# A change to a kernel

A Trainium2 kernel in raw Bass for eight cores. Each change is traced through the code before it is run; then its result is given, and at the end why.

## The inputs

From the reference program:

~~~python
kernel_name = 'mk_conv_preact_d2_conv_nchw8_758457'
_drawn_inputs = setup_inputs
def setup_inputs(seed: int = 0):
    np.random.seed(seed)
    _w = jnp.asarray
    def _rec_inputs():
        import jax
        import jax.numpy as jnp
        _gk = jax.random.key(seed)
        x = 1.508e-05 + 1 * jax.random.normal(jax.random.fold_in(_gk, 1), (8, 8, 1024, 1024), jnp.float32)
        return x
    x = _rec_inputs()
    def _L0_conv_setup():
        import jax, jax.numpy as jnp
        from jax import lax
        import numpy as np
        K = 13
        SIGMA = 6.0
        C = 8
        PAD = K // 2
        def _scipy_gaussian_kernel_2d(kernel_size: int, sigma: float) -> np.ndarray:
            radius = int(4.0 * sigma + 0.5)
            x = np.arange(-radius, radius + 1, dtype=np.float64)
            g1d = np.exp(-0.5 / (sigma * sigma) * x * x)
            g1d /= g1d.sum()
            delta = np.zeros(kernel_size, dtype=np.float64)
            delta[kernel_size // 2] = 1.0
            padded = np.pad(delta, radius, mode='symmetric')
            k1d = np.convolve(padded, g1d, mode='valid')
            k2d = np.outer(k1d, k1d)
            return k2d.astype(np.float32)
        key = jax.random.key(seed)
        x = jax.random.normal(key, (8, C, 1024, 1024), dtype=jnp.float32)
        k2d = _scipy_gaussian_kernel_2d(K, SIGMA)
        w = jnp.tile(jnp.asarray(k2d)[None, None], (C, 1, 1, 1))
        return {'x': x, 'w': w}
    _L0_conv_all = _L0_conv_setup()
    _L0_conv_in = {k: v for k, v in _L0_conv_all.items() if k in ('w', )}
    del _L0_conv_all
    def _L1_conv_setup():
        import jax, jax.numpy as jnp
        import numpy as np
        from jax import lax
        TEMPERATURE = 1.0
        def binarize(w, temperature=TEMPERATURE):
            replace = jnp.clip(w, -1.0, 1.0)
            mean = jnp.mean(jnp.abs(w), axis=(-1, -2, -3), keepdims=True)
            binary = jnp.sign(jnp.clip(w / max(temperature, 0.0), -1.0, 1.0))
            return (lax.stop_gradient(binary - replace) + replace) * mean
        key = jax.random.key(seed)
        k1, k2, k3 = jax.random.split(key, 3)
        x = jax.random.normal(k1, (16, 8, 1024, 1024), dtype=jnp.float32)
        weight = jax.random.normal(k2, (8, 8, 3, 3), dtype=jnp.float32)
        bias = jax.random.normal(k3, (8,), dtype=jnp.float32)
        return {'x': x, 'weight': weight, 'bias': bias}
    _L1_conv_all = _L1_conv_setup()
    _L1_conv_in = {k: v for k, v in _L1_conv_all.items() if k in ('weight', 'bias', )}
    del _L1_conv_all
    return {
        "x": x,
        "L0_conv_w": _L0_conv_in["w"],
        "L1_conv_weight": _L1_conv_in["weight"],
        "L1_conv_bias": _L1_conv_in["bias"],
    }
def setup_inputs(seed=0):
    import zlib
    import numpy as np
    out = dict(_drawn_inputs(seed))
    spreads = {}
    factors = {'L0_conv_w': 24.349}
    for name, (base, spread) in spreads.items():
        noise = np.random.default_rng([zlib.crc32(name.encode()), seed]).standard_normal(out[name].shape)
        drawn = base * np.exp(spread * noise) if base else spread * noise
        out[name] = jnp.asarray(drawn.astype(out[name].dtype))
    for name, factor in factors.items():
        out[name] = (out[name] * factor).astype(out[name].dtype)
    return out
~~~

## The kernel

This version passes the check below. Parts that the changes do not touch are left out, as marked.

~~~python
CORES, C, H, W = 8, 8, 1024, 1024
NCH = C
GROUP_CH = 2
NG = NCH // GROUP_CH
P = 128
K0, PAD0 = 13, 6
RB, CB = 16, 8
A_OUT, J_OUT = H // RB, W // CB
J_IN = J_OUT + 2
CH = CB // 2
P_HALF = RB * CH
SUB = 3
TRIPLES = A_OUT // SUB
A_IN = A_OUT + 1
PARTS = 4
SUM, ALT, BELOW, ABOVE = range(PARTS)
BLK_W = 3 * P
NB = 2 * BLK_W
TAP_SPLIT = (RB - PAD0) * CB
NW = PARTS * BLK_W
XCOLS = A_IN * J_IN
EDGE = (H * W - (A_IN - 2) * RB * (J_IN - 3) * CB) // P
P_T = 8
A_T = SUB * P_T
TILES = -(-TRIPLES // P_T)
CHUNKS = NCH * TILES
GROUP_CHUNKS = GROUP_CH * TILES
STEPS = PARTS * TILES
PIECES = 2 * TILES
PIECE_ROWS = [A_T // 2 * n for n in range(PIECES - 1)]
PIECE_ROWS += [(PIECE_ROWS[-1] + A_IN) // 2, A_IN]
PX = P_T * J_IN
PY = P_T * J_OUT
ROW_ORDER = (1, 2, 0)
NBN = 16
UNIT_STEPS = (1, 2, 3, 2) * 4
WEIGHT_STEP = (8, 5)
RING = 6
LEAD = PARTS
SIGNS_CHUNK = CHUNKS - GROUP_CHUNKS
GSCALE = 16.0
WSCALE = 1024.0
EPS = 1e-5
WIN, STEP = 16, 14
NWIN = (H - WIN) // STEP + 1
UNITS = -(-NWIN // 2)
UN = 8
FIRST_PIECES = ((slice(0, 1), slice(0, CB // 2)), (slice(0, 1), slice(CB // 2, CB)), (slice(1, 2), slice(0, CB)))
def build(nc, xb, edge, band, w0, centre, bias0, band1, band1_edge, w1, bias1, gmask, y1, y2):
    from contextlib import ExitStack
    from concourse import mybir
    F32, F16 = mybir.dt.float32, mybir.dt.float16
    ALU, ACT, AX = mybir.AluOpType, mybir.ActivationFunctionType, mybir.AxisListType
    def after(engine, signal, count):
        if count > 0:
            engine.wait_ge(signal, count)
    with ExitStack() as ctx:
        def sb(name, shape, dt=F32):
            return ctx.enter_context(nc.sbuf_tensor(name, shape, dt))
        def sem(name):
            return ctx.enter_context(nc.semaphore(name))
        acc = ctx.enter_context(nc.psum_tensor("acc", [P, 8, 512], F32))
        xs = [sb(f"x{s}", [P, XCOLS]) for s in range(3)]
        xv = [x[:].rearrange("p (a j) -> p a j", a=A_IN) for x in xs]
        mixed = sb("mixed", [P, 2 * PX])
        halves = sb("halves", [P, RING * 2 * PX], F16)
        hi = [halves[:, (2 * r) * PX:(2 * r + 1) * PX] for r in range(RING)]
        lo = [halves[:, (2 * r + 1) * PX:(2 * r + 2) * PX] for r in range(RING)]
        sides = sb("sides", [P, RING * PX], F16)
        side = [sides[:, r * PX:(r + 1) * PX] for r in range(RING)]
        half_sum, half_alt = sb("half_sum", [P, PY]), sb("half_alt", [P, PY])
        square_buf = sb("square_buf", [P, 2 * PY], F16)
        yst = sb("yst", [P, 2 * SUB * PY])
        bandf = sb("bandf", [P, NB])
        weights = [sb(f"weights{s}", [P, 2 * NW], F16) for s in range(2)]
        whi = [w[:, 0:NW] for w in weights]
        wlo = [w[:, NW:] for w in weights]
        both = [w[:].rearrange("p (h n) -> p h n", h=2) for w in weights]
        ctr = sb("ctr", [P, 2 * P])
        edge_buf = sb("edge_buf", [P, 2 * GROUP_CH * EDGE])
        edges = [edge_buf[:, s * GROUP_CH * EDGE:(s + 1) * GROUP_CH * EDGE] for s in range(2)]
        w0_first, w0_rest = [t.rearrange("p (c k) -> p c k", k=K0 * K0) for t in (
            half_sum[:, 0:GROUP_CH * K0 * K0], yst[:, 0:(NCH - GROUP_CH) * K0 * K0])]
        xbn = sb("xbn", [P, (2 * NBN + 1) * 6])
        mv, wmax, bias_c = sb("mv", [P, 2]), sb("wmax", [P, C]), sb("bias_c", [P, NCH])
        average = sb("average", [P, P])
        act_gate = sb("act_gate", [P, 1])
        vpart, dev, var, root, rroot, twice, rsig, sigma, total = [
            sb(n, [P, 1]) for n in ("vpart", "dev", "var", "root", "rroot", "twice", "rsig", "sigma",
                                    "total")]
        mean, unmean, unmean2 = [sb(n, [P, NG]) for n in ("mean", "unmean", "unmean2")]
        gain = [sb(f"gain{s}", [P, 1]) for s in range(2)]
        wgain = [sb(f"wgain{s}", [P, 1]) for s in range(2)]
        unscale, half_scale, half_unscale, level, unlevel = [
            sb(n, [P, NCH]) for n in ("unscale", "half_scale", "half_unscale", "level", "unlevel")]
        ysum, ysq = sb("ysum", [P, SUB * CHUNKS]), sb("ysq", [P, SUB * CHUNKS])
        last_sum = sb("last_sum", [P, NCH])
        UC = 2 * W
        JP = J_OUT + 2
# ... lines 100 to 111 left out
        mask = sb("mask", [P, NG])
        part_sums = sb("part_sums", [P, 2 * NCH])
        own, own_sums, moments = sb("own", [P, NCH]), sb("own_sums", [P, 2 * NCH]), sb("moments", [P, 2])
        sel = sb("sel", [P, NG])
        mean_x, mean_y, vr, rt, rrt, tw, rs, gain_y, shift_n = [
            sb(n, [P, 1]) for n in ("mean_x", "mean_y", "vr", "rt", "rrt", "tw", "rs", "gain_y", "shift_n")]
        piece_loaded = [[sem(f"piece_loaded{s}_{n}") for n in range(PIECES)] for s in range(3)]
        edge_loaded = [sem(f"edge_loaded{s}") for s in range(2)]
        band_loaded = sem("band_loaded")
        const_loaded, w0_first_loaded, w0_rest_loaded = [
            sem(n) for n in ("const_loaded", "w0_first_loaded", "w0_rest_loaded")]
        signs_loaded = sem("signs_loaded")
        average_ready, act_gate_ready = sem("average_ready"), sem("act_gate_ready")
        wmax_ready, dve_step = sem("wmax_ready"), sem("dve_step")
        part_mean_ready, mean_summed, mean_ready = sem("part_mean_ready"), sem("mean_summed"), sem("mean_ready")
        part_var_ready, var_summed = sem("part_var_ready"), sem("var_summed")
        var_ready, root_ready, gain_ready = sem("var_ready"), sem("root_ready"), sem("gain_ready")
        wgain_ready, centre_added, whi_ready, wlo_ready, weights_ready = (
            sem("wgain_ready"), sem("centre_added"), sem("whi_ready"), sem("wlo_ready"), sem("weights_ready"))
        mixed_ready, centred, last_centred, last_row_ready = (
            sem("mixed_ready"), sem("centred"), sem("last_centred"), sem("last_row_ready"))
        hi_ready, lo_ready = sem("hi_ready"), sem("lo_ready")
        side_ready = [sem(f"side_ready{r}") for r in range(RING)]
        part_done, half_sum_ready, half_alt_ready, shared_ready, rows_ready, squared = (
            sem("part_done"), sem("half_sum_ready"), sem("half_alt_ready"), sem("shared_ready"), sem("rows_ready"),
            sem("squared"))
        y_stored = [sem(f"y_stored{s}") for s in range(2)]
        yin_loaded = [sem(f"yin_loaded{s}") for s in range(UN)]
        signs_ready, sums_ready, sums_done = sem("signs_ready"), sem("sums_ready"), sem("sums_done")
        vr_ready, rt_ready, tables_ready = sem("vr_ready"), sem("rt_ready"), sem("tables_ready")
        u_norm_ready, u_hi_ready, u_lo_ready = sem("u_norm_ready"), sem("u_hi_ready"), sem("u_lo_ready")
        first_hi_ready, first_lo_ready, first_split_ready = (
            sem("first_hi_ready"), sem("first_lo_ready"), sem("first_split_ready"))
        u_split_ready, u_conv_done = sem("u_split_ready"), sem("u_conv_done")
        added = [sem(f"added{s}") for s in range(UN)]
        stored = [sem(f"stored{s}") for s in range(4)]
        def has_last_row(n):
            return n % TILES == TILES - 1
        def triples(n, part):
            q = min(P_T, TRIPLES - P_T * (n % TILES))
            return q + 1 if part in (BELOW, ABOVE) and has_last_row(n) else q
        def part_rows(t, q):
            return t.rearrange("p (a j) -> p a j", j=J_IN)[:, 0:q, :]
        def part_source(n, part):
            q = triples(n, part)
            if part in (SUM, ALT):
                return part_rows(mixed[:, part * PX:(part + 1) * PX], q)
            return x_rows(n, 1 if part == BELOW else 0, q)
        def x_rows(n, d, q):
            a = A_T * (n % TILES) + d
            return xv[n // TILES % 3][:, a:a + SUB * (q - 1) + 1:SUB, :]
        def y_rows(n, i, q):
            s = n % 2
            tile = yst[:, s * SUB * PY:(s + 1) * SUB * PY].rearrange("p (a j) -> p a j", j=J_OUT)
            return tile[:, i:i + SUB * (q - 1) + 1:SUB, :]
        def middle_rows(t, q):
            return t[:, 0:q * J_OUT].rearrange("p (a j) -> p a j", j=J_OUT)
        def sums(part, q):
            banks = acc[:, 2 * part:2 * part + 2, :].rearrange("p b (a j) -> p (b a) j", j=J_OUT)
            return banks[:, 0:q, :]
# ... lines 172 to 174 left out
        def stats_chunk(n):
            return n % GROUP_CHUNKS == GROUP_CHUNKS - 2 and n // GROUP_CHUNKS + 1 < NG
        def own_triples(n, i):
            return len(range(A_T * (n % TILES) + i, min(A_T * (n % TILES + 1), A_OUT), SUB))
        def piece_of(k, n):
            return piece_loaded[k % 3][n], 16 * (k // 3 + 1)
        def tile_stored(n):
            return y_stored[n % 2], 16 * (n // 2 + 1)
        def windows(u):
            return range(min(2, NWIN - 2 * u))
        def unit_added(u):
            return added[u % UN], u // UN + 1
        def unit_stored(u):
            twice = (u % 4 == 0) + (u == UNITS - 1)
            return stored[u % 4], 16 * (u // 4 + 1 + twice)
        block = ctx.enter_context(nc.Block())
        @block.sync
        def _(sp):
            def load_piece(k, n):
                cols = slice(PIECE_ROWS[n] * J_IN, PIECE_ROWS[n + 1] * J_IN)
                sp.dma_start(xs[k % 3][:, cols], xb[k, :, cols]).then_inc(piece_loaded[k % 3][n], 16)
            def load_w0(dst, k0, k1, loaded):
                sp.dma_start(dst, w0[k0:k1].partition_broadcast(P)).then_inc(loaded, 16)
            def load_band(k):
                after(sp, wlo_ready, k)
                sp.dma_start(bandf[:], band[k]).then_inc(band_loaded, 16)
            def load_edge(g):
                sp.dma_start(edges[g % 2], edge[g]).then_inc(edge_loaded[g % 2], 16)
            def stack_side(m):
                r = m % RING
                sp.wait_ge(hi_ready, m + 1)
                sp.dma_start(side[r][0:P_HALF], hi[r][0:P_HALF]).then_inc(side_ready[r], 16)
                sp.wait_ge(lo_ready, m + 1)
                sp.dma_start(side[r][P_HALF:P], lo[r][0:P_HALF]).then_inc(side_ready[r], 16)
            def store_tile(n):
                k, t = divmod(n, TILES)
                s, q = n % 2, RB * A_T * t
                a = min(A_T, A_OUT - A_T * t)
                tile = yst[:, s * SUB * PY:s * SUB * PY + a * J_OUT]
                sp.wait_ge(rows_ready, SUB * (n + 1))
                rows = y1[k:k + 1, q:q + RB * a, :].rearrange("k (a r) w -> (k r) a w", r=RB)
                rows = rows.rearrange("r a (c j) -> r c a j", c=CB)
                rows = rows.rearrange("r c a j -> (r c) a j")
                sp.dma_start(rows, tile.rearrange("p (a j) -> p a j", a=a)).then_inc(y_stored[s], 16)
            def load_unit(u):
                s = u % UN
                if u >= UN:
                    sp.wait_ge(*unit_added(u - UN))
                for w in windows(u):
                    q = STEP * (2 * u + w)
                    sp.dma_start(yin[s][:, w * W:(w + 1) * W],
                                 y1[:, q:q + WIN, :].rearrange("c q w -> q c w")).then_inc(yin_loaded[s], 16)
            def store_unit(u):
# ... lines 228 to 237 left out
                else:
                    for half in range(2):
                        cols = slice(half * W // 2, (half + 1) * W // 2)
                        sp.wait_ge(added[u % UN], u // UN + 1 + half)
                        sp.dma_start(y2[q:H, :, cols].rearrange("r c e -> (r c) e"),
                                     out[C:P, cols]).then_inc(stored[u % 4], 16)
            for n in range(PIECES):
                load_piece(0, n)
# ... lines 246 to 249 left out
            load_band(0)
            sp.dma_start(ctr[:], centre).then_inc(const_loaded, 16)
            sp.dma_start(bias_c[:], bias0).then_inc(const_loaded, 16)
            load_w0(w0_rest, GROUP_CH, NCH, w0_rest_loaded)
            for n in range(PIECES - LEAD):
                load_piece(2, n)
            LEAD_U = 6
            FIRST_UNITS = [PARTS * CHUNKS - back for back in (6, 5, 3, 2)]
            for m in range(-LEAD, PARTS * CHUNKS):
# ... lines 259 to 262 left out
                if m in FIRST_UNITS:
                    sp.wait_ge(*tile_stored(CHUNKS - TILES))
                    load_unit(FIRST_UNITS.index(m))
                if ahead < CHUNKS:
# ... lines 267 to 293 left out
            for s in range(4):
                sp.wait_ge(*unit_stored(UNITS - 4 + (s - UNITS) % 4))
        @block.gpsimd
        def _(pool):
            def mix(n, part):
                q = triples(n, ALT)
                one, two = {SUM: (1, 2), ALT: (2, 1), BELOW: (3, 1), ABOVE: (0, 2)}[part]
                if part == SUM:
                    k, t = divmod(n, TILES)
                    for i in range(2 * t, min(2 * t + 3, PIECES)):
                        pool.wait_ge(*piece_of(k, i))
                if part in (SUM, ALT):
                    after(pool, lo_ready, PARTS * (n - 1) + part + 1)
                else:
                    pool.wait_ge(mixed_ready, PARTS * n + part)
                nc.gpsimd.tensor_tensor(part_source(n, part)[:, 0:q, :], x_rows(n, one, q), x_rows(n, two, q),
                                        ALU.add if part == SUM else ALU.subtract).then_inc(mixed_ready, 1)
            def add_halves(n):
                q = triples(n, ALT)
                total = middle_rows(half_alt, q)
                pool.wait_ge(half_alt_ready, n + 1)
                nc.gpsimd.tensor_tensor(total, total, middle_rows(half_sum, q), ALU.add).then_inc(shared_ready, 1)
            nc.gpsimd.memset(average[:], 1.0 / P).then_inc(average_ready, 1)
            for n in range(CHUNKS):
                mix(n, SUM)
                mix(n, ALT)
                if n % GROUP_CHUNKS == 0:
                    pool.wait_ge(part_mean_ready, n // GROUP_CHUNKS + 1)
                mix(n, BELOW)
                if n >= 2:
                    add_halves(n - 2)
                mix(n, ABOVE)
            add_halves(CHUNKS - 2)
            add_halves(CHUNKS - 1)
        @block.tensor
        def _(pe):
            def average_means(g):
                pe.wait_ge(part_mean_ready, g + 1)
                nc.tensor.matmul(mean_of_all, average[:], mv[:, 0:1], start=True, stop=True).then_inc(mean_summed, 1)
            def average_vars(g):
                pe.wait_ge(part_var_ready, g + 1)
                nc.tensor.matmul(var_of_all, average[:], vpart[:], start=True, stop=True).then_inc(var_summed, 1)
            pe.wait_ge(average_ready, 1)
            average_means(0)
            average_vars(0)
            for m in range(PARTS * CHUNKS):
                n, part = divmod(m, PARTS)
                k, r, q = n // TILES, m % RING, triples(n, part)
                if stats_chunk(n) and part == ALT:
                    pe.wait_ge(rows_ready, SUB * (n - 1) + BELOW)
                    average_means(n // GROUP_CHUNKS + 1)
                if stats_chunk(n) and part == BELOW:
                    pe.wait_ge(rows_ready, SUB * n)
                    average_vars(n // GROUP_CHUNKS + 1)
                if part == SUM:
                    after(pe, half_sum_ready, n)
                    pe.wait_ge(weights_ready, 2 * k + 1)
                elif part == ALT:
                    after(pe, half_alt_ready, n)
                    after(pe, rows_ready, SUB * (n - 1) + 1 if n >= 1 else 0)
                    pe.wait_ge(weights_ready, 2 * k + 2)
                elif n >= 1:
                    pe.wait_ge(rows_ready, SUB * (n - 1) + part)
# ... lines 357 to 428 left out
        def _(act):
            def take_root(g):
                act.wait_ge(var_ready, g + 1)
                nc.scalar.activation(root[:], var[:], ACT.Sqrt).then_inc(root_ready, 1)
            def centre_sum(n):
                g = n // GROUP_CHUNKS
                act.wait_ge(mixed_ready, PARTS * n + SUM + 1)
                act.wait_ge(mean_ready, g + 1)
                src = part_source(n, SUM)
                nc.scalar.activation(src, src, ACT.Identity, bias=unmean2[:, g:g + 1]).then_inc(centred, 1)
            def centre_last_rows(n):
                k, g = n // TILES, n // GROUP_CHUNKS
                rows = xv[k % 3][:, A_IN - 2:A_IN, :]
                nc.scalar.activation(rows, rows, ACT.Identity, bias=unmean[:, g:g + 1]).then_inc(last_centred, 1)
                act.wait_ge(last_centred, k + 1)
            def high_part(m):
# ... lines 445 to 454 left out
                nc.scalar.activation(part_rows(hi[m % RING], triples(n, part)), part_source(n, part), ACT.Identity,
                                     scale=gain[g % 2][:]).then_inc(hi_ready, 1)
            def copy_half_sum(n):
                k, q = n // TILES, triples(n, SUM)
                act.wait_ge(part_done, PARTS * n + SUM + 1)
                if n >= 1:
                    act.wait_ge(shared_ready, n)
                    act.wait_ge(rows_ready, SUB * (n - 1) + 1)
                nc.scalar.activation(middle_rows(half_sum, q), sums(SUM, q), ACT.Identity, bias=level[:, k:k + 1],
                                     scale=half_scale[:, k:k + 1]).then_inc(half_sum_ready, 1)
            def copy_half_alt(n):
                k, q = n // TILES, triples(n, ALT)
                act.wait_ge(part_done, PARTS * n + ALT + 1)
                after(act, rows_ready, SUB * n)
                nc.scalar.activation(middle_rows(half_alt, q), sums(ALT, q), ACT.Identity,
                                     scale=half_scale[:, k:k + 1]).then_inc(half_alt_ready, 1)
            def finish_last_row(n):
                k, q = n // TILES, triples(n, ABOVE)
                act.wait_ge(part_done, PARTS * n + ABOVE + 1)
                act.wait_ge(rows_ready, SUB * n + 1)
                nc.scalar.activation(y_rows(n, 0, q)[:, q - 1, :], sums(ABOVE, q)[:, q - 1, :], ACT.Identity,
                                     bias=level[:, k:k + 1], scale=unscale[:, k:k + 1],
                                     accum_out=last_sum[:, k:k + 1]).then_inc(last_row_ready, 1)
            def square_rows(n, i):
                k, q, done = n // TILES, own_triples(n, i), SUB * n + ROW_ORDER.index(i)
                junk = square_buf[:, done % 2 * PY:done % 2 * PY + q * J_OUT].rearrange("p (a j) -> p a j", j=J_OUT)
                act.wait_ge(rows_ready, done + 1)
                after(act, squared, done - 1)
                nc.scalar.activation(junk, y_rows(n, i, q), ACT.Square, bias=unlevel[:, k:k + 1],
                                     accum_out=ysq[:, done:done + 1]).then_inc(squared, 1)
            def high_weights(k):
                act.wait_ge(wgain_ready, k + 1)
                act.wait_ge(centre_added, k + 1)
                after(act, part_done, STEPS * (k - 1))
                nc.scalar.activation(whi[k % 2][:, NB:], bandf[:], ACT.Identity,
                                     scale=wgain[k % 2][:]).then_inc(whi_ready, 1)
            act.wait_ge(act_gate_ready, 1)
            nc.scalar.activation(act_gate[:], act_gate[:], ACT.Sqrt)
            take_root(0)
            centre_sum(0)
            high_part(0)
            high_weights(0)
            for m in range(1, LEAD):
                high_part(m)
            for n in range(CHUNKS):
                k, t = divmod(n, TILES)
                g, tile = divmod(n, GROUP_CHUNKS)
                for part in range(PARTS):
                    m = PARTS * n + part
                    if m + LEAD < PARTS * CHUNKS:
                        if part == SUM:
                            centre_sum(n + 1)
                        high_part(m + LEAD)
                    if part == ALT:
                        copy_half_sum(n)
                        if n >= 1:
                            square_rows(n - 1, 2)
                    if part == BELOW:
                        copy_half_alt(n)
                        if n >= 1:
                            square_rows(n - 1, 0)
                    if k + 1 < NCH and m % STEPS == WEIGHT_STEP[(k + 1) % GROUP_CH] + 1:
                        high_weights(k + 1)
                    if part == SUM and n >= 1:
                        square_rows(n - 1, 1)
                        if has_last_row(n - 1):
                            finish_last_row(n - 1)
                    if part == BELOW and tile == GROUP_CHUNKS - 2 and g + 1 < NG:
                        take_root(g + 1)
            square_rows(CHUNKS - 1, 1)
            square_rows(CHUNKS - 1, 2)
            finish_last_row(CHUNKS - 1)
            square_rows(CHUNKS - 1, 0)
            def split_unit(u):
                v = u % UN
                nw = len(windows(u))
                act.wait_ge(yin_loaded[v], 32 * (u // UN) + 16 * nw)
                if u == 2:
                    act.wait_ge(first_lo_ready, 3)
                else:
                    act.wait_ge(u_lo_ready, u - 2)
                nc.scalar.activation(u_nrm[u % 2][:, 0:nw * W], yin[v][:, 0:nw * W], ACT.Identity, bias=shift_n[:],
                                     scale=gain_y[:]).then_inc(u_norm_ready, 1)
                if u >= 4:
                    act.wait_ge(*unit_added(u - 4))
                act.wait_ge(u_norm_ready, u - 1)
                nc.scalar.activation(u_parts[u % 4][:, 0:nw, 0, :, 1:1 + J_OUT],
                                     u_nrm[u % 2].rearrange("p (w c j) -> p w c j", w=2, c=CB)[:, 0:nw],
                                     ACT.Identity).then_inc(u_hi_ready, 1)
            def first_high(u, ws, cs, ready):
                dst = u_parts[u][:, ws, 0, cs, 1:1 + J_OUT]
                src = yin[u].rearrange("p (w c j) -> p w c j", c=CB, j=J_OUT)[:, ws, cs]
                nc.scalar.activation(dst, src, ACT.Identity, bias=shift_n[:], scale=gain_y[:]).then_inc(ready, 1)
            def window_borders(u, w, lows, ready):
                dst = u_parts[u][:, w]
                act.wait_ge(first_lo_ready, lows)
                nc.scalar.activation(dst[:, :, CB - 1, 0:1], dst[:, :, 0, 1:2], ACT.Identity)
                nc.scalar.activation(dst[:, :, 0, J_OUT + 1:J_OUT + 2],
                                     dst[:, :, CB - 1, J_OUT:J_OUT + 1], ACT.Identity).then_inc(ready, 1)
            def borders(u):
                dst = u_parts[u % 4][:, 0:len(windows(u))]
                act.wait_ge(u_lo_ready, u)
                nc.scalar.activation(dst[:, :, :, CB - 1, 0:1], dst[:, :, :, 0, 1:2], ACT.Identity)
                nc.scalar.activation(dst[:, :, :, 0, J_OUT + 1:J_OUT + 2],
                                     dst[:, :, :, CB - 1, J_OUT:J_OUT + 1], ACT.Identity).then_inc(u_split_ready, 1)
            act.wait_ge(vr_ready, 1)
            nc.scalar.activation(rt[:], vr[:], ACT.Sqrt, scale=-1.0).then_inc(rt_ready, 1)
            act.wait_ge(tables_ready, 1)
            act.wait_ge(yin_loaded[0], 32)
# ... lines 564 to 574 left out
        def _(dve):
            steps = [0]
            def link(ins):
                steps[0] += 1
                ins.then_inc(dve_step, 1)
                dve.wait_ge(dve_step, steps[0])
            def x_stats(g, start, stop):
                for unit in range(start, stop):
                    c, n = divmod(unit, NBN)
                    k = GROUP_CH * g + c
                    a0, a1 = 1 + 4 * n, min(1 + 4 * (n + 1), A_IN - 1)
                    for i in range(PIECES):
                        if (a0 if n else 0) <= PIECE_ROWS[i] < a1:
                            dve.wait_ge(*piece_of(k, i))
                    last = nc.vector.bn_stats(xbn[:, unit * 6:(unit + 1) * 6], xv[k % 3][:, a0:a1, 1:J_IN - 2])
                    if unit == GROUP_CH * NBN - 1:
                        link(last)
            def edge_stats(g):
                dve.wait_ge(edge_loaded[g % 2], 16 * (g // 2 + 1))
                nc.vector.bn_stats(xbn[:, 2 * NBN * 6:], edges[g % 2])
            def x_mean_parts(g):
                nc.vector.bn_aggr(mv[:], xbn[:]).then_inc(part_mean_ready, 1)
            def x_var_parts(g):
                dve.wait_ge(mean_summed, g + 1)
                link(nc.vector.tensor_tensor(dev[:], mean_of_all, mv[:, 0:1], ALU.subtract))
                nc.vector.tensor_scalar(vpart[:], dev[:], dev[:], mv[:, 1:2], ALU.mult,
                                        ALU.add).then_inc(part_var_ready, 1)
                nc.vector.tensor_scalar(unmean2[:, g:g + 1], mean_of_all, -2.0, None, ALU.mult)
                nc.vector.tensor_scalar(unmean[:, g:g + 1], mean_of_all, -1.0, None, ALU.mult)
                nc.vector.tensor_scalar(mean[:, g:g + 1], mean_of_all, 1.0, None, ALU.mult).then_inc(mean_ready, 1)
                dve.wait_ge(mean_ready, g + 1)
            def x_gain(g):
                dve.wait_ge(var_summed, g + 1)
                nc.vector.tensor_scalar(var[:], var_of_all, 1.0, EPS, ALU.mult, ALU.add).then_inc(var_ready, 1)
                dve.wait_ge(root_ready, g + 1)
                link(nc.vector.reciprocal(rroot[:], root[:]))
                link(nc.vector.tensor_scalar(twice[:], var[:], rroot[:], root[:], ALU.mult, ALU.add))
                nc.vector.tensor_scalar(sigma[:], twice[:], 0.5, None, ALU.mult)
                link(nc.vector.reciprocal(rsig[:], twice[:]))
                nc.vector.tensor_scalar(gain[g % 2][:], rsig[:], 2.0 * GSCALE, None, ALU.mult).then_inc(gain_ready, 1)
                dve.wait_ge(gain_ready, g + 1)
            def largest_weight(src, k0, k1, loaded):
                dve.wait_ge(loaded, 16)
                nc.vector.tensor_reduce(wmax[:, k0:k1], src, AX.X, ALU.max,
                                        apply_absolute_value=True).then_inc(wmax_ready, 1)
            def weight_scale(k):
                g = k // GROUP_CH
                link(nc.vector.tensor_scalar(total[:], wmax[:, k:k + 1], sigma[:], 1.0 / WSCALE, ALU.add, ALU.mult))
                nc.vector.reciprocal(wgain[k % 2][:], total[:]).then_inc(wgain_ready, 1)
                nc.vector.tensor_scalar(level[:, k:k + 1], mean[:, g:g + 1], bias_c[:, k:k + 1], None, ALU.add)
                for scale, factor in ((unscale, 1.0), (half_scale, 0.5), (half_unscale, -0.5)):
                    nc.vector.tensor_scalar(scale[:, k:k + 1], total[:], factor / GSCALE, None, ALU.mult)
                nc.vector.tensor_scalar(unlevel[:, k:k + 1], mean[:, g:g + 1], bias_c[:, k:k + 1], -1.0,
                                        ALU.add, ALU.mult)
                dve.wait_ge(wgain_ready, k + 1)
            def add_centre(k):
                dve.wait_ge(band_loaded, 16 * (k + 1))
                bands = bandf[:].rearrange("p (t b o) -> p t b o", t=2, b=3)
                taps = ctr[:].rearrange("p (b o) -> p b o", b=2)
                for part, cols in ((ABOVE, slice(0, TAP_SPLIT)), (BELOW, slice(TAP_SPLIT, P))):
                    f = bands[:, part - BELOW, 0:2, cols]
                    last = nc.vector.scalar_tensor_tensor(out=f, in0=taps[:, :, cols], scalar=sigma[:], in1=f,
                                                          op0=ALU.mult, op1=ALU.add)
                last.then_inc(centre_added, 1)
            def low_weights(k):
                dve.wait_ge(whi_ready, k + 1)
                nc.vector.scalar_tensor_tensor(out=wlo[k % 2][:, NB:], in0=bandf[:], scalar=wgain[k % 2][:],
                                               in1=whi[k % 2][:, NB:], op0=ALU.mult,
                                               op1=ALU.subtract).then_inc(wlo_ready, 1)
            def mix_weights(k):
                dve.wait_ge(wlo_ready, k + 1)
                for part, op in ((SUM, ALU.add), (ALT, ALU.subtract)):
                    t0, t1, out = [both[k % 2][:, :, i * BLK_W:(i + 1) * BLK_W] for i in (ABOVE, BELOW, part)]
                    nc.vector.tensor_tensor(out, t0, t1, op).then_inc(weights_ready, 1)
            def low_half(m):
                n, part = divmod(m, PARTS)
                g, q = n // GROUP_CHUNKS, triples(n, part)
                dve.wait_ge(hi_ready, m + 1)
                nc.vector.scalar_tensor_tensor(out=part_rows(lo[m % RING], q), in0=part_source(n, part),
                                               scalar=gain[g % 2][:], in1=part_rows(hi[m % RING], q), op0=ALU.mult,
                                               op1=ALU.subtract).then_inc(lo_ready, 1)
            def finish_rows(n, i, part, scale, rest):
                k, q, done = n // TILES, triples(n, ALT), SUB * n + ROW_ORDER.index(i)
                dve.wait_ge(part_done, PARTS * n + part + 1)
                nc.vector.scalar_tensor_tensor(out=y_rows(n, i, q), in0=sums(part, q), scalar=scale[:, k:k + 1],
                                               in1=middle_rows(rest, q), op0=ALU.mult, op1=ALU.add,
                                               accum_out=ysum[:, done:done + 1]).then_inc(rows_ready, 1)
            def finish_middle(n):
                dve.wait_ge(half_alt_ready, n + 1)
                if n >= 2:
                    dve.wait_ge(squared, SUB * (n - 1))
                    dve.wait_ge(*tile_stored(n - 2))
                finish_rows(n, 1, ALT, half_unscale, half_sum)
            def finish_outer(n, i, part):
                dve.wait_ge(shared_ready, n + 1)
                if part == ABOVE and has_last_row(n):
                    dve.wait_ge(last_row_ready, n // TILES + 1)
                finish_rows(n, i, part, unscale, half_alt)
            def prepare_signs():
                dve.wait_ge(signs_loaded, 16 * 5)
                for raw, plus in ((b1f, pos), (edge1[:], edge_pos[:])):
                    link(nc.vector.tensor_scalar(plus, raw, 0.0, None, ALU.is_gt))
                    link(nc.vector.tensor_scalar(raw, raw, 0.0, None, ALU.is_lt))
                nc.vector.tensor_tensor(edge_pos[:], edge_pos[:], edge1[:], ALU.subtract)
                link(nc.vector.tensor_tensor(sign[:], pos, b1f, ALU.subtract))
                rows = sign[:].rearrange("p (t r c) -> p t r c", t=3, r=WIN)[:, :, 0:WIN:WIN - 1, :]
                nc.vector.tensor_tensor(rows, rows, edge_pos[:].rearrange("p (t r c) -> p t r c", t=3, r=2), ALU.add)
                link(nc.vector.tensor_reduce(wabs[:], w1s[:], AX.X, ALU.add, apply_absolute_value=True))
                nc.vector.tensor_scalar(oscale[:], wabs[:], 1.0 / (C * 9 * GSCALE), None, ALU.mult).then_inc(signs_ready, 1)
            def own_group():
                for c in range(GROUP_CH):
                    nc.vector.tensor_scalar(own[:, c::GROUP_CH], mask[:], float(P) / (GROUP_CH * H * W), None, ALU.mult)
                link(nc.vector.tensor_tensor(sel[:], mean[:], mask[:], ALU.mult))
                link(nc.vector.tensor_reduce(mean_x[:], sel[:], AX.X, ALU.add))
                link(nc.vector.tensor_tensor(mean_x[:], mean_x[:], bias_p[:], ALU.add))
            def tables():
# ... lines 691 to 697 left out
                nc.vector.tensor_reduce(part_sums[:, NCH:], ysq[:].rearrange("p (k t) -> p k t", k=NCH), AX.X,
                                        ALU.add).then_inc(sums_ready, 1)
                dve.wait_ge(sums_done, 1)
                for half in range(2):
# ... lines 702 to 705 left out
                link(nc.vector.scalar_tensor_tensor(out=vr[:], in0=moments[:, 0:1], scalar=moments[:, 0:1],
                                                    in1=moments[:, 1:2], op0=ALU.mult, op1=ALU.subtract))
                nc.vector.tensor_scalar(vr[:], vr[:], 0.0, -EPS, ALU.min, ALU.add).then_inc(vr_ready, 1)
                nc.vector.tensor_scalar(mean_y[:], moments[:, 0:1], mean_x[:], None, ALU.add)
                dve.wait_ge(rt_ready, 1)
# ... lines 711 to 715 left out
                nc.vector.tensor_scalar(shift_n[:], mean_y[:], rs[:], 2.0 * GSCALE, ALU.mult,
                                        ALU.mult).then_inc(tables_ready, 1)
            def low_windows(u, ws, cs, ready):
                src = u_nrm[u % 2].rearrange("p (w c j) -> p w c j", w=2, c=CB)[:, ws, cs]
                dst = u_parts[u % 4]
                nc.vector.tensor_tensor(dst[:, ws, 1, cs, 1:1 + J_OUT], src, dst[:, ws, 0, cs, 1:1 + J_OUT],
                                        ALU.subtract).then_inc(ready, 1)
            def normalise_windows(u, ws):
                cols = slice(ws.start * W, ws.stop * W)
                link(nc.vector.tensor_scalar(u_nrm[u][:, cols], yin[u][:, cols], gain_y[:], shift_n[:],
                                             ALU.mult, ALU.add))
            def u_low_half(u):
                dve.wait_ge(u_hi_ready, u)
                low_windows(u, slice(0, len(windows(u))), slice(0, CB), u_lo_ready)
            def add_banks(u, b0, b1):
                cols = slice(b0 * W // 2, b1 * W // 2)
                bank = 4 * (u % 2)
                nc.vector.scalar_tensor_tensor(
                    out=yout[u % 4][:, cols], in0=acc[:, bank + b0:bank + b1, :].rearrange("p b e -> p (b e)"),
                    scalar=oscale[:], in1=yin[u % UN][:, cols], op0=ALU.mult, op1=ALU.add).then_inc(added[u % UN], 1)
            nc.vector.memset(act_gate[:], 1.0).then_inc(act_gate_ready, 1)
            x_stats(0, 0, NBN)
            edge_stats(0)
            x_stats(0, NBN, GROUP_CH * NBN)
            x_mean_parts(0)
            x_var_parts(0)
            largest_weight(w0_first, 0, GROUP_CH, w0_first_loaded)
            x_gain(0)
            dve.wait_ge(wmax_ready, 1)
            dve.wait_ge(const_loaded, 16 * 2)
            weight_scale(0)
            add_centre(0)
            low_half(0)
            low_weights(0)
            mix_weights(0)
            for m in range(1, LEAD):
                if m == BELOW:
                    largest_weight(w0_rest, GROUP_CH, NCH, w0_rest_loaded)
                    dve.wait_ge(wmax_ready, 2)
                low_half(m)
            for n in range(CHUNKS):
                k, t = divmod(n, TILES)
                g, tile = divmod(n, GROUP_CHUNKS)
                for part in range(PARTS):
                    m = PARTS * n + part
                    if part == SUM and n >= 1:
                        finish_outer(n - 1, 2, BELOW)
                    if part == ALT and n >= 1:
                        finish_outer(n - 1, 0, ABOVE)
                    if part == ABOVE:
                        finish_middle(n)
                    if m + LEAD < PARTS * CHUNKS:
                        low_half(m + LEAD)
                    if g + 1 < NG:
                        step = PARTS * tile + part
                        if step < len(UNIT_STEPS):
                            if step == PARTS * TILES - 1:
                                edge_stats(g + 1)
                            x_stats(g + 1, sum(UNIT_STEPS[:step]), sum(UNIT_STEPS[:step + 1]))
                        if tile == GROUP_CHUNKS - 2:
                            if part == SUM:
                                x_mean_parts(g + 1)
                            if part == ALT:
                                x_var_parts(g + 1)
                            if part == BELOW:
                                x_gain(g + 1)
                    if k + 1 < NCH:
                        if m % STEPS == WEIGHT_STEP[(k + 1) % GROUP_CH]:
                            weight_scale(k + 1)
                            add_centre(k + 1)
                        if m % STEPS == WEIGHT_STEP[(k + 1) % GROUP_CH] + 1:
                            low_weights(k + 1)
                            mix_weights(k + 1)
                    if (n, part) == (SIGNS_CHUNK + 1, SUM):
                        prepare_signs()
                    if (n, part) == (SIGNS_CHUNK + 2, SUM):
                        own_group()
            finish_outer(CHUNKS - 1, 2, BELOW)
            finish_outer(CHUNKS - 1, 0, ABOVE)
            tables()
            dve.wait_ge(tables_ready, 1)
            dve.wait_ge(yin_loaded[0], 32)
            for n, (ws, cs) in enumerate(FIRST_PIECES):
                if cs.start == 0:
                    normalise_windows(0, ws)
                dve.wait_ge(first_hi_ready, n + 1)
                low_windows(0, ws, cs, first_lo_ready)
            dve.wait_ge(yin_loaded[1], 32)
            normalise_windows(1, slice(0, 2))
            u_low_half(1)
            for n in (CHUNKS - 2, CHUNKS - 1):
# ... lines 807 to 819 left out
def layouts(x, w0, w1, bias):
# ... lines 821 to 830 left out
    half, r, c4, part, bj, ro, co = np.meshgrid(*[np.arange(n) for n in (2, RB, CH, 2, 3, RB, CB)], indexing="ij")
# ... lines 832 to 848 left out
    return {
        "xb": blocks.reshape(CORES, NCH, P, XCOLS), "edge": edge.reshape(CORES, NG, P, GROUP_CH * EDGE),
        "band": band, "w0": w0.reshape(C, K0 * K0), "centre": centre,
        "bias0": np.tile(bias, (P, 1)), "band1": band1.reshape(P, 3 * P), "band1_edge": band1_edge.reshape(P, 3 * 2 * C),
        "w1": np.tile(w1.reshape(C, C * 9), (WIN, 1)), "bias1": np.tile(bias.reshape(C, 1), (WIN, 1)),
        "gmask": gmask,
    }
def kernel(x, L0_conv_w, L1_conv_weight, L1_conv_bias):
# ... lines 857 to 864 left out
    for name, a in laid.items():
# ... lines 866 to 868 left out
        args.append(nc.dram_tensor("in_" + name, one.shape, mybir.dt.from_np(one.dtype), kind="ExternalInput").ap())
    F32 = mybir.dt.float32
    y1 = nc.dram_tensor("y1", (C, H, W), F32, kind="Internal").ap()
    y2 = nc.dram_tensor("y2", (H, C, W), F32, kind="ExternalOutput").ap()
# ... lines 873 to 877 left out
~~~

## The check

Each version is built for the chip and then run in the instruction-level simulator with its race detector on. The run must end, and the outputs must be finite and agree with the reference within bounds. A version can fail by a data race, a semaphore race, a deadlock, NaN or inf, wrong values, a read of memory that it has not written, or a refusal by the build. The simulator fills memory that was never written with NaN and refuses most reads of bytes that still belong to an earlier tile.

## Change 1, to the kernel above

~~~diff
--- before.py
+++ after.py
@@ -34,7 +34,7 @@
 ROW_ORDER = (1, 2, 0)
 NBN = 16
 UNIT_STEPS = (1, 2, 3, 2) * 4
-WEIGHT_STEP = (8, 5)
+WEIGHT_STEP = (7, 5)
 RING = 6
 LEAD = PARTS
 SIGNS_CHUNK = CHUNKS - GROUP_CHUNKS
@@ -76,7 +76,7 @@
         whi = [w[:, 0:NW] for w in weights]
         wlo = [w[:, NW:] for w in weights]
         both = [w[:].rearrange("p (h n) -> p h n", h=2) for w in weights]
-        ctr = sb("ctr", [P, 2 * P])
+        ctr, sigma_taps = sb("ctr", [P, 2 * P]), sb("sigma_taps", [P, 2 * P])
         edge_buf = sb("edge_buf", [P, 2 * GROUP_CH * EDGE])
         edges = [edge_buf[:, s * GROUP_CH * EDGE:(s + 1) * GROUP_CH * EDGE] for s in range(2)]
         w0_first, w0_rest = [t.rearrange("p (c k) -> p c k", k=K0 * K0) for t in (
@@ -128,6 +128,7 @@
         var_ready, root_ready, gain_ready = sem("var_ready"), sem("root_ready"), sem("gain_ready")
         wgain_ready, centre_added, whi_ready, wlo_ready, weights_ready = (
             sem("wgain_ready"), sem("centre_added"), sem("whi_ready"), sem("wlo_ready"), sem("weights_ready"))
+        taps_ready, band_scaled = sem("taps_ready"), sem("band_scaled")
         mixed_ready, centred, last_centred, last_row_ready = (
             sem("mixed_ready"), sem("centred"), sem("last_centred"), sem("last_row_ready"))
         hi_ready, lo_ready = sem("hi_ready"), sem("lo_ready")
@@ -313,16 +314,45 @@
                 total = middle_rows(half_alt, q)
                 pool.wait_ge(half_alt_ready, n + 1)
                 nc.gpsimd.tensor_tensor(total, total, middle_rows(half_sum, q), ALU.add).then_inc(shared_ready, 1)
+            def add_centre(k):
+                pool.wait_ge(wgain_ready, k + 1)
+                pool.wait_ge(band_loaded, 16 * (k + 1))
+                bands = bandf[:].rearrange("p (t b o) -> p t b o", t=2, b=3)
+                if k % GROUP_CH == 0:
+                    nc.gpsimd.tensor_scalar(sigma_taps[:], ctr[:], sigma[:], None, ALU.mult).then_inc(taps_ready, 1)
+                    pool.wait_ge(taps_ready, k // GROUP_CH + 1)
+                taps = sigma_taps[:].rearrange("p (b o) -> p b o", b=2)
+                for part, cols in ((ABOVE, slice(0, TAP_SPLIT)), (BELOW, slice(TAP_SPLIT, P))):
+                    f = bands[:, part - BELOW, 0:2, cols]
+                    last = nc.gpsimd.tensor_tensor(f, f, taps[:, :, cols], ALU.add)
+                last.then_inc(centre_added, 1)
+            def low_weights(k):
+                pool.wait_ge(whi_ready, k + 1)
+                nc.gpsimd.tensor_tensor(wlo[k % 2][:, NB:], bandf[:], whi[k % 2][:, NB:],
+                                        ALU.subtract).then_inc(wlo_ready, 1)
+            def mix_weights(k):
+                pool.wait_ge(wlo_ready, k + 1)
+                for part, op in ((SUM, ALU.add), (ALT, ALU.subtract)):
+                    t0, t1, out = [both[k % 2][:, :, i * BLK_W:(i + 1) * BLK_W] for i in (ABOVE, BELOW, part)]
+                    nc.gpsimd.tensor_tensor(out, t0, t1, op).then_inc(weights_ready, 1)
             nc.gpsimd.memset(average[:], 1.0 / P).then_inc(average_ready, 1)
             for n in range(CHUNKS):
+                k, t = divmod(n, TILES)
                 mix(n, SUM)
                 mix(n, ALT)
+                if t == 0:
+                    if k == 0:
+                        add_centre(k)
+                    low_weights(k)
+                    mix_weights(k)
                 if n % GROUP_CHUNKS == 0:
                     pool.wait_ge(part_mean_ready, n // GROUP_CHUNKS + 1)
                 mix(n, BELOW)
                 if n >= 2:
                     add_halves(n - 2)
                 mix(n, ABOVE)
+                if t == TILES - 1 and k + 1 < NCH:
+                    add_centre(k + 1)
             add_halves(CHUNKS - 2)
             add_halves(CHUNKS - 1)
         @block.tensor
@@ -486,8 +516,10 @@
                 act.wait_ge(wgain_ready, k + 1)
                 act.wait_ge(centre_added, k + 1)
                 after(act, part_done, STEPS * (k - 1))
-                nc.scalar.activation(whi[k % 2][:, NB:], bandf[:], ACT.Identity,
-                                     scale=wgain[k % 2][:]).then_inc(whi_ready, 1)
+                nc.scalar.activation(bandf[:], bandf[:], ACT.Identity,
+                                     scale=wgain[k % 2][:]).then_inc(band_scaled, 1)
+                act.wait_ge(band_scaled, k + 1)
+                nc.scalar.activation(whi[k % 2][:, NB:], bandf[:], ACT.Identity).then_inc(whi_ready, 1)
             act.wait_ge(act_gate_ready, 1)
             nc.scalar.activation(act_gate[:], act_gate[:], ACT.Sqrt)
             take_root(0)
@@ -513,7 +545,7 @@
                         copy_half_alt(n)
                         if n >= 1:
                             square_rows(n - 1, 0)
-                    if k + 1 < NCH and m % STEPS == WEIGHT_STEP[(k + 1) % GROUP_CH] + 1:
+                    if k + 1 < NCH and m % STEPS == PARTS * (TILES - 1):
                         high_weights(k + 1)
                     if part == SUM and n >= 1:
                         square_rows(n - 1, 1)
@@ -627,25 +659,6 @@
                 nc.vector.tensor_scalar(unlevel[:, k:k + 1], mean[:, g:g + 1], bias_c[:, k:k + 1], -1.0,
                                         ALU.add, ALU.mult)
                 dve.wait_ge(wgain_ready, k + 1)
-            def add_centre(k):
-                dve.wait_ge(band_loaded, 16 * (k + 1))
-                bands = bandf[:].rearrange("p (t b o) -> p t b o", t=2, b=3)
-                taps = ctr[:].rearrange("p (b o) -> p b o", b=2)
-                for part, cols in ((ABOVE, slice(0, TAP_SPLIT)), (BELOW, slice(TAP_SPLIT, P))):
-                    f = bands[:, part - BELOW, 0:2, cols]
-                    last = nc.vector.scalar_tensor_tensor(out=f, in0=taps[:, :, cols], scalar=sigma[:], in1=f,
-                                                          op0=ALU.mult, op1=ALU.add)
-                last.then_inc(centre_added, 1)
-            def low_weights(k):
-                dve.wait_ge(whi_ready, k + 1)
-                nc.vector.scalar_tensor_tensor(out=wlo[k % 2][:, NB:], in0=bandf[:], scalar=wgain[k % 2][:],
-                                               in1=whi[k % 2][:, NB:], op0=ALU.mult,
-                                               op1=ALU.subtract).then_inc(wlo_ready, 1)
-            def mix_weights(k):
-                dve.wait_ge(wlo_ready, k + 1)
-                for part, op in ((SUM, ALU.add), (ALT, ALU.subtract)):
-                    t0, t1, out = [both[k % 2][:, :, i * BLK_W:(i + 1) * BLK_W] for i in (ABOVE, BELOW, part)]
-                    nc.vector.tensor_tensor(out, t0, t1, op).then_inc(weights_ready, 1)
             def low_half(m):
                 n, part = divmod(m, PARTS)
                 g, q = n // GROUP_CHUNKS, triples(n, part)
@@ -744,10 +757,7 @@
             dve.wait_ge(wmax_ready, 1)
             dve.wait_ge(const_loaded, 16 * 2)
             weight_scale(0)
-            add_centre(0)
             low_half(0)
-            low_weights(0)
-            mix_weights(0)
             for m in range(1, LEAD):
                 if m == BELOW:
                     largest_weight(w0_rest, GROUP_CH, NCH, w0_rest_loaded)
@@ -782,10 +792,6 @@
                     if k + 1 < NCH:
                         if m % STEPS == WEIGHT_STEP[(k + 1) % GROUP_CH]:
                             weight_scale(k + 1)
-                            add_centre(k + 1)
-                        if m % STEPS == WEIGHT_STEP[(k + 1) % GROUP_CH] + 1:
-                            low_weights(k + 1)
-                            mix_weights(k + 1)
                     if (n, part) == (SIGNS_CHUNK + 1, SUM):
                         prepare_signs()
                     if (n, part) == (SIGNS_CHUNK + 2, SUM):
~~~

### Trace

1. Hunks in order.
 - `WEIGHT_STEP` (8, 5) becomes (7, 5): the DVE step of `weight_scale` for even channels.
 - New SBUF tensor `sigma_taps` [128, 256] F32.
 - New semaphores `taps_ready`, `band_scaled`.
 - Pool gains `add_centre`, `low_weights`, `mix_weights`, touching `bandf`, `ctr`, `sigma`, `whi`, `wlo`, `both`.
 - ACT `high_weights` scales `bandf` in place, then copies it to `whi`; it is called at `m % STEPS == PARTS * (TILES - 1)`.
 - DVE loses the three functions, their calls and their waits.

2. Constants. A_OUT = 64, TRIPLES = 21, TILES = 3, CHUNKS = 24, STEPS = 12, GROUP_CHUNKS = 6. ACT calls `high_weights(k+1)` at m = 12k+8. DVE calls `weight_scale(k+1)` at 12k+5 for odd k+1 and at 12k+7 for even. Pool calls `add_centre(k+1)` at the end of chunk 3k+2 and `low_weights(k+1)` inside chunk 3k+3.

3. Does `weight_scale` at step 7 see the new group's sigma? For k = 1, g = 0, tile 4 is n = 4. `x_var_parts(1)` runs at m = 17 and `x_gain(1)` at m = 18; `weight_scale(2)` runs at m = 19. `sigma` is written before the linked `reciprocal(rsig...)` and the `gain_ready` wait. `mean` column 1 is written at m = 17 with its own wait. Step 7 is late enough.

4. Startup cycle? Pool: mix SUM(0), mix ALT(0), then `add_centre(0)` on `wgain_ready` 1. DVE reaches `weight_scale(0)` after `root_ready`, from ACT `take_root(0)`, the first real ACT work. ACT then does `centre_sum(0)` (mixed_ready 1, mean_ready 1), `high_part(0)`, and `high_weights(0)` on `centre_added` 1. Pool supplies it, then waits `whi_ready` 1, which ACT gives. DVE meanwhile waits `hi_ready` 1 in `low_half(0)`, issued before `high_weights(0)`. Mix BELOW(0) comes after `mix_weights(0)`, and on ACT nothing before the later `high_part(2)` needs it. No cycle.

5. Middle trip, k = 1 to channel 2. Pool ends chunk 5 with mix ABOVE, then `add_centre(2)` on `wgain_ready` 3. DVE at m = 19 needs hi_ready 24 for `low_half(23)`, whose source is mix ABOVE(5), already issued; at m = 17 `finish_outer(3, 0, ABOVE)` needs shared_ready 4, given by `add_halves(3)` in chunk 5 before mix ABOVE. So wgain 3 arrives. Pool then does mix SUM(6), on lo_ready 21, which DVE gives at m = 16. ACT at m = 20 runs `centre_sum(6)`, needing mixed_ready 25, then `high_part(24)`, then `high_weights(2)`: centre_added 3 precedes mix SUM(6). Its `part_done` count is 12, channel 0 finished. Pool then gets `whi_ready` 3 after mix ALT(6). PE at m = 24 waits weights_ready 5. Everything points backwards.

6. Last trip. `add_centre(7)` is at the end of chunk 20, wgain 8 from m = 77; ACT `high_weights(7)` at m = 80; Pool `low_weights(7)` in chunk 21; PE at m = 84 waits weights_ready 15. Counts total 8 for wlo and 16 for weights, as before. At n = 23 the guard `k + 1 < NCH` stops the call.

7. `bandf` ownership. DMA `load_band(k)` waits `wlo_ready` k. Readers and writers for channel k-1 are the Pool adds, ACT's scale, ACT's copy and Pool's subtract; the subtract follows `whi_ready`, which follows the rest, and itself posts wlo_ready. Pool waits `band_loaded` 16(k+1) before adding; at most one load is in flight because of the wlo gate. Could SP block too early, now that wlo_ready comes later? The place of the call is left out. The printed producers of wlo_ready k need only steps up to about 12(k-2)+8, whose side stacks run LEAD ahead; no printed line closes a loop. The position itself stays unread.

8. In-place scale on ACT. `band_scaled` is waited at k+1 before the copy reads `bandf`, so the read-after-write is ordered. Then low = scaled minus F16 high, the same quantity as before with one F32 rounding. The values hold.

9. Pool hazards. The Trainium skill's GPSIMD page warns that consecutive Pool instructions are no barrier between cores reading each other's partitions. All operands here are partition-aligned, so each core reads its own 16; besides, `taps_ready` and `wlo_ready` are waited. The two centre adds touch disjoint t blocks, and only the second increments. Each core runs its queue in order, and completion needs all eight, so the first add is finished too.

10. New reads. `ctr`: DVE waits const_loaded 32 before `weight_scale(0)`, whose wgain_ready Pool waits on. `sigma`: written before wgain. `sigma_taps`: filled for k = 0, 2, 4, 6 before its adds; odd k reuse the same group's sigma. Operands are all SBUF, so the PSUM prohibition for GpSimd is not met.

11. Write-after-read on `sigma`: `x_gain(1)` at m = 18 overwrites it, while Pool read it in `add_centre(0)`. That read leads to centre_added, then ACT `high_weights(0)`, then hi_ready 2, which DVE waits on. `wgain` slot 0 is rewritten at m = 19, long after the same chain. Ordered.

12. Removed DVE signals. `wgain_ready` is posted before `level`, `unscale` and `half_scale` are written, and DVE no longer posts anything weight-related afterwards. Does ACT `copy_half_sum` read those columns too early? For n >= 1 it waits `rows_ready` SUB*(n-1)+1; for n = 3k+3 that is `finish_middle(3k+2)` at m = 12k+11, after 12k+7. For n = 0, `part_done` 1 needs step 0, whose lower stack waits `lo_ready` 1 on SP, issued after `weight_scale(0)`; PE's own wait is left out. `square_rows` follows rows_ready. Covered.

13. Weight slots. Pool's writes to SUM and ALT of `both[k % 2]` follow `whi_ready`, which ACT posts after `part_done` for channel k-2. PE waits 2k+1 for SUM and 2k+2 for ALT; BELOW and ABOVE come after ALT.

14. Space: growth is 1024 bytes per partition, and some tensors are left out, so the total cannot be formed. Large printed tensors come to about 201 KiB against about 208 KiB usable. Two more semaphores leave the count under the 256 on the core, of which some are reserved.

15. Weighing. No fault followed from the printed lines. The riskiest new access is ACT's read of `half_scale` and `level`, written after the increment; `act.wait_ge(rows_ready, SUB * (n - 1) + 1)` closes it, and the lo_ready chain for chunk 0. Residual risk lies in SBUF space and the unseen `load_band` position. The forecast is that the version passes.

Verdict before the run: it passes the check (chance of passing: 79 in 100).

### Result

The version passed the check. It also gave the right result on a Trainium2 chip.

## Why change 1 passed

A near version deadlocked:

~~~text
DeadlockException: Deadlock detected!
simulate(): machine quiescent with 5 timeline(s) still parked — deadlock:
  Core 0: PL waits for DVE, DVE waits for PL.
  Core 0: PL is stuck at I-846 (EventSemaphore, just before kernel.py:322): wgain_ready (Sem137) is 2 and must be >= 3. DVE I-5903 (Reciprocal, kernel.py:655) would add 1, but comes 4 instructions after I-5897, where DVE is stuck; 5 more instructions would add to it.
  Core 0: DVE is stuck at I-5897 (EventSemaphore, just before kernel.py:672): shared_ready (Sem159) is 4 and must be >= 5. PL I-867 (TensorTensor, kernel.py:316) would add 1, but comes 13 instructions after I-846, where PL is stuck; 19 more instructions would add to it.
[cut]
~~~

From that version to this one:

~~~diff
--- before.py
+++ after.py
@@ -35,5 +35,5 @@
 NBN = 16
 UNIT_STEPS = (1, 2, 3, 2) * 4
-WEIGHT_STEP = (8, 5)
+WEIGHT_STEP = (7, 5)
 RING = 6
 LEAD = PARTS
@@ -546,5 +546,5 @@
                         if n >= 1:
                             square_rows(n - 1, 0)
-                    if k + 1 < NCH and m % STEPS == WEIGHT_STEP[0]:
+                    if k + 1 < NCH and m % STEPS == PARTS * (TILES - 1):
                         high_weights(k + 1)
                     if part == SUM and n >= 1:
~~~

The place most easily broken is the new wait at the end of a Pool chunk. Pool runs `add_centre(k + 1)` there and stops at `pool.wait_ge(wgain_ready, k + 1)`; everything later on Pool's queue, including the next `add_halves`, waits behind it. DVE must therefore reach `weight_scale(k + 1)` without needing anything from Pool's next chunk.

For channel 2, Pool stops after chunk 5, with `add_halves(3)` issued: shared_ready can reach 4. With `WEIGHT_STEP = (7, 5)`, `weight_scale(2)` falls at m = 19. DVE's last earlier shared_ready wait is `finish_outer(3, 0, ABOVE)` at m = 17, for 4.

With (8, 5) it falls at m = 20, behind `finish_outer(4, 2, BELOW)`, which needs shared_ready 5 from `add_halves(4)` in chunk 6. The message shows that cycle: "wgain_ready (Sem137) is 2 and must be >= 3" and "shared_ready (Sem159) is 4 and must be >= 5". Odd channels use step 5, whose `finish_outer(3k, 0, ABOVE)` needs shared_ready 3k+1, which `add_halves(3k)` gives in chunk 3k+2, before the wait.

In the original kernel step 8 was safe: DVE ran `add_centre` itself and Pool never waited on wgain_ready. The deciding rule, in-order waits across two engines, comes from code and message.

The trace in hindsight. The forecast was right. Step 5 decided it: it placed `weight_scale(2)` at m = 19 and found that DVE needs only shared_ready 4 before it, "given by `add_halves(3)` in chunk 5", ahead of Pool's wgain wait. Step 15 nevertheless named the `half_scale` read as the riskiest access, rather than the wait loop that the near version shows.

Step 7 left the position of `load_band` open and step 12 left out PE's own wait, both on unprinted lines; step 14 could not total the space. The build and the pass settle space and the `load_band` position for the simulator, and the separate chip run gave the right result.

To carry over. When work moves to another engine that then waits for a producer's signal, list every wait that the producer meets before posting it, and check that each one that depends on the waiting engine, directly or through other engines, is served by instructions ahead of the new wait on its queue. A one-step shift in the producer's loop can cross that boundary.
